# A change to a kernel

A Trainium2 kernel in raw Bass. Each change is traced through the code before it is run; then its result is given, and at the end why.

## The inputs

From the reference program:

~~~python
kernel_name = 'mk_pixart_seq_d1_seqx_r4_8f379d'
~~~

The reference program's inputs, by name, type and shape:

~~~text
x: float32 [8, 512, 256]
cond_1024: float32 [8, 256]
ctx_1024: float32 [8, 64, 256]
L0_xcond_ln_gamma: float32 [256]
L0_xcond_ln_beta: float32 [256]
L0_xcond_Wq: float32 [256, 256]
L0_xcond_Wk: float32 [256, 256]
L0_xcond_Wv: float32 [256, 256]
L0_xcond_router_W: float32 [768, 3]
L0_xcond_router_b: float32 [3]
L0_xcond_e_w1: float32 [3, 768, 512]
L0_xcond_e_b1: float32 [3, 512]
L0_xcond_e_w2: float32 [3, 512, 256]
L0_xcond_e_b2: float32 [3, 256]
L0_xcond_gate_w1: float32 [768, 256]
L0_xcond_gate_b1: float32 [256]
L0_xcond_gate_w2: float32 [256, 256]
L0_xcond_gate_b2: float32 [256]
L0_xcond_out_w: float32 [256, 256]
L0_xcond_out_b: float32 [256]
~~~

## The kernel

This version passes the check below. Parts that the changes do not touch are left out, as marked.

~~~python
from contextlib import ExitStack
import concourse.bass as bass
from concourse import mybir
F32 = mybir.dt.float32
F32R = mybir.dt.float32r
ALU = mybir.AluOpType
ACT = mybir.ActivationFunctionType
AX_X = mybir.AxisListType.X
PART = 128
LN_EPS = 1e-05
SPLIT_PASSES = ((0, 0), (0, 1), (1, 0))
HI, LO = 0, 1
def build(nc, x, cond, ctx, ln_gamma, ln_beta, Wq, Wk, Wv, router_W, router_b,
          e_w1, e_b1, e_w2, e_b2, gate_w1, gate_b1, gate_w2, gate_b2, out_w, out_b, out):
    B, T, H = x.shape
    NP = ctx.shape[1]
    E, _, R = e_w1.shape
    KC = H // PART
    NT = T // PART
    GB = H // PART
# ... lines 21 to 23 left out
    RP = 4
# ... lines 25 to 34 left out
    QUADS = 4
    QROWS = PART // QUADS
    assert QUADS * KC * QROWS == H
# ... lines 38 to 41 left out
    with es:
# ... lines 43 to 46 left out
        xn = sb("xn", [PART, NT, H])
        NJ = T // QROWS
        xq = sb("xq", [PART, NJ, H // QUADS])
        quad = sb("quad", [PART, NJ, H // QUADS])
# ... lines 51 to 55 left out
        VCOLS = [slice(RP + c.start if g else 0, RP + c.stop) for g, c in enumerate(COLS)]
        vw_pair = sb("vw_pair", [PART, 2, VCOL], F32R)
        vw = sb("vw", [PART, 2, VCOL], F32R)
        w2 = sb("w2", [PART, 2, E * EB, H], F32R)
        gw2 = sb("gw2", [PART, 2, GB, H], F32R)
        SC = NP + 2 * RP
# ... lines 62 to 80 left out
        NROWS = NB + 4 * KC + E * KC + B * KC
# ... lines 82 to 85 left out
        cols = sb("cols", [PART, NROWS])
# ... lines 87 to 94 left out
        lb = sb("lb", [8, RP])
        lb_diag = sb("lb_diag", [8, B, RP])
        lb_bc = sb("lb_bc", [PART, B, RP])
# ... lines 98 to 107 left out
        lge = sb("lge", [QROWS, NJ, E])
        ph = sb("ph", [QROWS, RP * NJ])
        phT = sb("phT", [QROWS, RP * NJ])
        ph_et = ph[:, 0:E * NJ].rearrange("p (e j) -> p j e", j=NJ)
        xhat_dram = nc.dram_tensor("xhat_dram", [T, H], F32, kind="Internal").ap()
        prob_dram = nc.dram_tensor("prob_dram", [RP, T], F32, kind="Internal").ap()
        raw = ExitStack()
        w1v = raw.enter_context(nc.sbuf_tensor("w1v", [PART, KC, VCOL], F32))
        vT = raw.enter_context(nc.sbuf_tensor("vT", [PART, KC, B * NP], F32))
        STAGES = 3
        stage = raw.enter_context(nc.sbuf_tensor("stage", [PART, STAGES, KC, 512], F32))
        work = raw.enter_context(nc.sbuf_tensor("work", [PART, 5120], F32))
        ctx_raw = work[:, 0:1024].rearrange("p (t h) -> p t h", t=4)
        pT = work[:, 1024:2048].rearrange("p (k n) -> p k n", k=KC)
        wkT = work[:, 2048:2560].rearrange("p (k n) -> p k n", k=KC)
        gT = work[:, 2560:3072].rearrange("p (k n) -> p k n", k=KC)
        wv_raw = work[:, 3072:3584].rearrange("p (k n) -> p k n", k=KC)
        wq_raw = work[:, 3584:4096].rearrange("p (k n) -> p k n", k=KC)
        wk_raw = work[:, 4096:4608].rearrange("p (k n) -> p k n", k=KC)
        wqT = work[:, 4608:5120].rearrange("p (k n) -> p k n", k=KC)
        acc = work[:, 0:1024].rearrange("p (m t) -> p m t", m=KC)
        tg = work[:, 1024:2048].rearrange("p (m t) -> p m t", m=KC)
        tmp = work[:, 2048:3072].rearrange("p (m t) -> p m t", m=KC)
        p_bc = [work[:, 3072:3584], p_bc12[:, 0, :], p_bc12[:, 1, :]]
        tgp = [p_bc[0], p_bc[E - 1]]
        acc_blocks = acc.rearrange("p m (j b) -> p m j b", b=QROWS)
        tmp_blocks = tmp.rearrange("p m (j b) -> p m j b", b=QROWS)
        ow_in = work[:, 3072:3584].rearrange("p (k n) -> p k n", k=KC)
        ow_raw = work[:, 3584:4096].rearrange("p (k n) -> p k n", k=KC)
        ewT = work[:, 4096:5120].rearrange("p (k n) -> p k n", k=KC)
        raw.close()
        w1v_lo = sb("w1v_lo", [PART, KC, VCOL], F32R)
        vT_lo = sb("vT_lo", [PART, KC, B * NP], F32R)
        HI_STAGE = (None, 2, 0, 1)
        stage_hi = sb("stage_hi", [PART, STAGES, KC, 512], F32R)
        kept = sb("kept", [PART, 3584])
        work_hi = sb("work_hi", [PART, 5120 - 3584], F32R)
        VGATE = VCOLS[0].stop
        w1v_hi = [work_hi[:, 0:KC * VGATE].rearrange("p (k n) -> p k n", k=KC)] \
            + [stage_hi[:, i, :, :] for i in HI_STAGE[1:]]
        vT_hi = work_hi[:, KC * VGATE:KC * VGATE + KC * (B * NP - PART)] \
            .rearrange("p (k n) -> p k n", k=KC)
# ... lines 150 to 155 stand in the diff
        ZBIAS_BANK = (2, 5, 7, 7)
        ZB, AB, MB = (0, 1, 2), (3, 4, 5), (6, 7)
        LAST_BANK = MB[1]
        s_x = sem("s_x")
        s_x1w, s_x1r = sem("s_x1w"), sem("s_x1r")
        s_xhw, s_xhr, s_turn, s_xq = (sem(n) for n in ("s_xhw", "s_xhr", "s_turn", "s_xq"))
        s_pw, s_pbc, s_phc = sem("s_pw"), sem("s_pbc"), sem("s_phc")
        s_rows, s_eb2, s_ctx, s_wk, s_wq, s_wv = (sem(n) for n in ("s_rows", "s_eb2", "s_ctx", "s_wk", "s_wq", "s_wv"))
        s_wr, s_ow, s_owq, s_gw2 = (sem(n) for n in ("s_wr", "s_ow", "s_owq", "s_gw2"))
        s_w1v = [sem(f"s_w1v{c}") for c in range(NG)]
        s_stage = [sem(f"s_stage{i}") for i in range(STAGES)]
        s_dup = [sem(f"s_dup{c}") for c in range(NG)]
        s_out = sem("s_out")
        s_pool0 = sem("s_pool0")
        s_prep = sem("s_prep")
        s_warm = sem("s_warm")
        s_pv = sem("s_pv")
        s_pa = sem("s_pa")
        s_w1hi, s_w1lo = sem("s_w1hi"), sem("s_w1lo")
        s_gwhi, s_gwlo = sem("s_gwhi"), sem("s_gwlo")
        s_zbc = sem("s_zbc")
        s_zb = sem("s_zb")
        s_b2p, s_b2o = sem("s_b2p"), sem("s_b2o")
        s_vwp, s_phi, s_plo = sem("s_vwp"), sem("s_phi"), sem("s_plo")
        s_vhi, s_vlo = sem("s_vhi"), sem("s_vlo")
        s_ewT = sem("s_ewT")
        s_fold, s_fhi, s_flo = sem("s_fold"), sem("s_fhi"), sem("s_flo")
        s_ve, s_rstd, s_xhat = sem("s_ve"), sem("s_rstd"), sem("s_xhat")
        s_xT, s_nf, s_nhi, s_nlo = sem("s_xT"), sem("s_nf"), sem("s_nhi"), sem("s_nlo")
        s_sc, s_d, s_e, s_wc, s_whi, s_wT = (sem(n) for n in ("s_sc", "s_d", "s_e", "s_wc", "s_whi", "s_wT"))
        s_vr, s_lg, s_lgq, s_d3, s_e3, s_ph = (sem(n) for n in ("s_vr", "s_lg", "s_lgq", "s_d3", "s_e3", "s_ph"))
        s_z = sem("s_z")
        s_h = sem("s_h")
        s_hlo = sem("s_hlo")
        s_w2 = sem("s_w2")
        s_acc = sem("s_acc")
        s_comb = sem("s_comb")
        s_tg = sem("s_tg")
        s_gate, s_tgp, s_pair, s_base, s_tgq = (sem(n) for n in ("s_gate", "s_tgp", "s_pair", "s_base", "s_tgq"))
        s_y, s_yq = sem("s_y"), sem("s_yq")
        s_o = sem("s_o")
        s_vc = sem("s_vc")
# ... lines 198 to 215 left out
        def plan(engine, b, j, when):
# ... lines 217 to 219 left out
            for now in at.get(j, ()) if nxt < B else ():
# ... lines 221 to 234 left out
                    "wlo": ((nxt,), {}, {"dve": ["w_lo"]}),
                    "vr": ((of,), {"act": ["vr_copy"]}, {}),
                    "lg": ((of,), {}, {"dve": ["logit_turn", "router_max"]}),
                    "rm": ((of,), {}, {"dve": ["router_max"]}),
                    "px": ((of,), {"act": ["exp_router"]}, {}),
                    "pr": ((of,), {}, {"dve": ["router_prob"]}),
                    "vwp": (((b + 1) // 2, n), {"act": ["pair_hi"], "dve": ["pair_lo"]}, {}),
                    "ewT": ((n,), {}, {"dve": ["ew_turn"]}),
                    "b2": ((), {}, {}),
                    "b2o": ((), {}, {"dve": ["b2_out"]}),
                    "xt": ((nxt,), {}, {"dve": ["x_turn"]}),
                    "fold": ((n,), {"act": ["fold_hi"], "dve": ["fold_lo"]}, {}),
                    "zb": ((n,), {"dve": ["z_bias"]}, {}),
                    "split": ((n,), {}, {"act": ["w1_hi"], "dve": ["w1_lo"]}),
                    "shi": ((n,), {}, {"act": ["w1_hi"]}),
                    "slo": ((n,), {}, {"dve": ["w1_lo"]}),
                    "vsplit": ((n,), {}, {"act": ["v_hi"], "dve": ["v_lo"]}),
                }[name]
                if engine == "pe":
                    steps += [(name, *args)] if when == ("mid" if inner else "pre") and name in PE_STEPS else []
                else:
                    early, late = ("post", "post") if inner and engine == "act" else \
                        ("mid", "mid") if inner else ("pre", "post")
                    steps += [(f, *args) for f in pre.get(engine, []) if when == early]
                    steps += [(f, *args) for f in post.get(engine, []) if when == late]
            if when == "post" and engine == "act" and j == GB + LAG - 1:
                steps.append(("gate_tanh", b))
            if when == "post" and engine == "act" and j == GB + LAG + 1:
                steps.append(("gate_factor", b))
            if when == "post" and engine == "dve":
                if b == 0 and j in FIRST_NORM:
                    steps.append(("stats" if j == FIRST_NORM[0] else "normalise", 1))
                if b >= 1 and j == 3:
                    steps.append(("y_turn", b - 1))
                norm_slots = NORM_SLOTS[b]
                if b + 2 < B and j in norm_slots:
                    steps.append(("stats" if j == norm_slots[0] else "normalise", b + 2))
                if 1 <= b < B - 2 and j == NB - 1:
                    steps.append(("x_turn", b + 2))
                if b == 1 and j == 2:
                    steps.append(("x_turn", 2))
            return steps
        def run_plan(steps, engine, b, j, when):
# ... lines 278 to 286 stand in the diff
            return (s_x1r, 16 * QUADS) if b == TURN0 else (s_xhr, 16 * QUADS * (b - TURN0))
        def quad_rows(v):
            if len(v.shape) == 2:
                return v.rearrange("(q k a) n -> k q a n", k=KC, a=QROWS)
            return v.rearrange("(q k a) -> k q a", k=KC, a=QROWS)
        def quad_cols(m):
            return m.rearrange("p (q k a) -> p k q a", k=KC, a=QROWS)
        small = {"gate_b1": (C_B1, gate_b1.rearrange("(r c) -> r c", c=PART)),
                 "e_b1": (C_B1 + GB, e_b1.rearrange("e (i c) -> (e i) c", c=PART)),
                 "gamma": (C_GAMMA, quad_rows(ln_gamma)),
                 "beta": (C_BETA, quad_rows(ln_beta)),
                 "cond": (C_COND, cond.rearrange("b (i c) -> (b i) c", c=PART)),
                 "gate_b2": (C_GB2, quad_rows(gate_b2)),
                 "out_b": (C_OUTB, quad_rows(out_b))}
        ROW_LOADS = len(small) + 2
        def load_router(eng):
            eng.dma_start(router_rows[0:KC, :].rearrange("k (q c) -> k q c", q=QUADS),
                          router_W[0:H, :].rearrange("(q k a) e -> k q (a e)", k=KC, a=QROWS)).then_inc(s_rows, 16)
            eng.dma_start(router_rows[KC:RK, :], router_W[H:3 * H, :].rearrange("(k p) e -> k (p e)", p=PART))\
                .then_inc(s_rows, 16)
        def load_expert_bias(eng):
            src = e_b2.rearrange("e (q k a) -> k e q a", k=KC, a=QROWS)
            for k in range(KC):
                dst = rows[C_B2 + k * E:C_B2 + (k + 1) * E, :].rearrange("e (q a) -> e q a", a=QROWS)
                eng.dma_start(dst, src[k]).then_inc(s_eb2, 16)
        def load_rows(eng, name):
            first, src = small[name]
            dst = rows[first:first + src.shape[0], :]
            if len(src.shape) == 3:
                dst = dst.rearrange("k (q a) -> k q a", a=QROWS)
            eng.dma_start(dst, src).then_inc(s_rows, 16)
        def quad_view(tokens, q):
            cols = slice(q * (H // QUADS), (q + 1) * (H // QUADS))
            return tokens.rearrange("(j b) h -> b j h", b=QROWS)[:, :, cols]
        def half_tokens(m):
            return slice(m * NJ // KC, (m + 1) * NJ // KC)
        def quad_of(tile, q):
            return tile[q * QROWS:(q + 1) * QROWS, :, :]
        def turn_x(eng, b):
            eng.wait_ge(s_xhat, b + 1)
            if b > TURN0:
                eng.wait_ge(*x_turned(b - 1))
            written, turned = (s_x1w, s_x1r) if b == TURN0 else (s_xhw, s_xhr)
# ... lines 330 to 340 left out
        def _(sp):
# ... lines 342 to 368 left out
            def first_layer(g, part):
                w = gate_w1 if g == 0 else e_w1[g - 1]
                return w[part * H:(part + 1) * H, :]
# ... lines 372 to 375 left out
            def load_staged(kind, g):
# ... lines 377 to 391 left out
                if kind == "w2":
                    dst = stage[:, u % STAGES, :, :].rearrange("p k n -> p (k n)").rearrange(
                        "p (j c) -> p j c", c=H // QUADS)
# ... lines 395 to 476 left out
        def _(pe):
            readers = {}
            def take(i, last_reader=None):
                if i in readers:
                    pe.wait_ge(*readers[i])
                readers[i] = last_reader
                return bank[i]
            def split_product(dst, pairs, first=True, last=True):
                n = len(pairs) * len(SPLIT_PASSES)
                i = 0
                for lhs, rhs in pairs:
                    for a, c in SPLIT_PASSES:
                        mm = pe.matmul(dst, lhs(a), rhs(c), start=first and i == 0, stop=last and i == n - 1)
                        i += 1
                return mm
            def x_transpose(b):
                pe.wait_ge(s_xhat, b + 1)
                for k in range(KC):
                    dst = take(MB[k], (s_nf, KC * b + k + 1))
                    for t in range(NT):
                        mm = pe.transpose(dst[:, t:NT * PART:NT], xhat0[:, t, k * PART:(k + 1) * PART], ident[:, :])
                mm.then_inc(s_xT, 1)
            def scores(b):
                dst = take(MB[0], (s_lgq, b + 1))
# ... lines 501 to 505 left out
                for k in range(KC):
                    pe.wait_ge(s_nlo, KC * b + k + 1)
                    mm = pe.matmul(dst[0:SC, :], qkr[:, HI, k, b, :], nx[:, b % 2, LO, k, :], start=False, stop=False,
                                   skip_group_check=True)
                mm.then_inc(s_sc, 1)
            def logits(b):
                pe.wait_ge(s_wT, b + 1)
                pe.wait_ge(s_vr, b + 1)
                pe.matmul(bank[MB[0]][0:SC, :], vr[:, :], wT[:, b % 2, :], start=False, stop=True,
                          skip_group_check=True).then_inc(s_lg, 1)
            def pair_product(pair, g):
                pe.wait_ge(s_w1v[g], 16)
                done = (s_plo, NG * pair + g + 1)
                dst = take((PAIR_BANK if pair else FIRST_PAIR_BANK)[g], done)
# ... lines 520 to 522 left out
                if pair == 0:
                    for k in range(KC):
                        mm = pe.matmul(dst[:, 0:n], vT[:, k, 0:PART], w1v[:, k, VCOLS[g]],
                                       start=k == 0, stop=k == KC - 1)
                else:
# ... lines 528 to 534 left out
                    mm = split_product(dst[:, 0:n], [(lambda part, k=k: v[part][:, k, :],
                                                      lambda part, k=k: w[part][:, k, :]) for k in range(KC)])
                mm.then_inc(s_vwp, 1)
            def w2_fold(e):
                pe.wait_ge(s_ewT, e + 1)
                pe.wait_ge(s_owq, KC)
                for i in range(EB):
                    if i % 2 == 0:
                        dst = take(MB[i // 2], (s_flo, 2 * e + i // 2 + 1))
                    for k in range(KC):
                        mm = pe.matmul(dst[:, (i % 2) * H:(i % 2 + 1) * H], ewT[:, k, i * PART:(i + 1) * PART],
                                       ow_raw[:, k, :], start=k == 0, stop=k == KC - 1)
                    if i % 2 == 1:
                        mm.then_inc(s_fold, 1)
            def anchor_product(g):
                i, arrived = stage_of("c", g)
                pe.wait_ge(*arrived)
                dst = take(ZBIAS_BANK[g], (s_zb, g + 1))
                for c in range(COUNT[g]):
                    for k in range(KC):
                        mm = pe.matmul(dst[:, c * B:(c + 1) * B], stage[:, i, k, c * PART:(c + 1) * PART],
                                       cols[:, C_COND + k:C_COND + B * KC:KC], start=k == 0, stop=k == KC - 1)
                mm.then_inc(s_zbc, 1)
            def b2_product():
                pe.wait_ge(s_owq, KC)
                pe.wait_ge(s_pv, PV["cols"])
                dst = take(B2_BANK, (s_b2o, 1))
                for m in range(KC):
                    for k in range(KC):
                        mm = pe.matmul(dst[:, m * E:(m + 1) * E], ow_raw[:, k, m * PART:(m + 1) * PART],
                                       cols[:, C_B2 + k * E:C_B2 + (k + 1) * E], start=k == 0, stop=k == KC - 1)
                mm.then_inc(s_b2p, 1)
            steps = {"sc": scores, "lg": logits, "vwp": pair_product,
                     "b2": b2_product, "fold": w2_fold, "zb": anchor_product}
            done = 0
            def prep(name, mm):
                nonlocal done
                done += 1
                assert PREP[name] == done
                mm.then_inc(s_prep, 1)
            def product(name, i, reader, lhs, rhs, n=B * NP, m=PART):
                dst = take(i, reader)
                for k in range(KC):
                    mm = pe.matmul(dst[0:m, 0:n], lhs(k), rhs(k), start=k == 0, stop=k == KC - 1)
                prep(name, mm)
            def turn(name, i, reader, raw):
                dst = take(i, reader)
                for j in range(KC):
                    for k in range(KC):
                        mm = pe.transpose(dst[:, j * H + k:(j + 1) * H:KC], raw[:, k, j * PART:(j + 1) * PART], ident[:, :])
                prep(name, mm)
            def keep_busy(n):
# ... lines 587 to 599 stand in the diff
                for t in range(4):
                    mm = pe.transpose(dst[:, t:4 * PART:4], ctx_raw[:, t, k * PART:(k + 1) * PART], ident[:, :])
# ... lines 602 to 624 stand in the diff
            pe.transpose(dst[:, 0:NROWS], rows, ident[0:NROWS, 0:NROWS])
            for e in range(E):
# ... lines 627 to 636 stand in the diff
            scores(0)
            pe.wait_ge(s_pv, PV["cols"])
            product("lb", 5, (s_pv, PV["lb"]), lambda k: cols[:, C_COND + k:C_COND + B * KC:KC],
                    lambda k: wr[:, 2 * KC + k, :], n=RP, m=B)
            anchor_product(0)
            pe.wait_ge(s_pa, PA["vT1"])
            pair_product(0, 0)
            pair_product(0, 1)
            pe.wait_ge(s_pv, PV["lb"])
            prep("lb_bc", pe.matmul(take(5, (s_pv, PV["lb_bc"]))[:, 0:B * RP], ones8[:, :],
                                    lb_diag[:, :, :].rearrange("p b c -> p (b c)"), start=True, stop=True))
            def first_layer_nx(s):
                b, j = divmod(s, NB)
                g = GROUP_OF[j]
                if b == 0 and j == FIRST[g]:
                    pe.wait_ge(s_w1hi, g + 1)
                    pe.wait_ge(s_w1lo, g + 1)
                if j == 0:
                    pe.wait_ge(s_nlo, KC * (b + 1))
                    pe.wait_ge(s_nhi, KC * (b + 1))
                if s == SLOTS - 1:
                    pe.wait_ge(s_h, 2 * (s - 2))
                dst = (bank[ZB[s % 3]] if s >= 3 else take(ZB[s % 3]))[:, :]
                block = slice(j * PART, (j + 1) * PART)
                split_product(dst, [(lambda part, k=k: w1n[:, part, k, block],
                                     lambda part, k=k: nx[:, b % 2, part, k, :]) for k in range(KC)], last=False)
            def first_layer_evidence(s):
                b, j = divmod(s, NB)
                g = GROUP_OF[j]
                if j == 0:
                    pe.wait_ge(s_wT, b + 1)
                if j == FIRST[g]:
                    pe.wait_ge(s_dup[g], 32 * (b + 1))
                for part in (HI, LO):
                    mm = pe.matmul(bank[ZB[s % 3]][:, :], vw[:, part, RP + j * PART:RP + (j + 1) * PART],
                                   wT[:, b % 2, :], start=False, stop=part == LO)
                mm.then_inc(s_z, 1)
            def second_half(s, m, last_low=False, tokens=slice(0, T)):
                b, j = divmod(s, NB)
                g = GROUP_OF[j]
                c = j - FIRST[g]
                u = 2 * (NG * b + g) + m
                place = AB[u % 3] if tokens.start == 0 else LAST_BANK
                if c == 0:
                    take(place, (s_tg, 2 * b + m + 1) if g == 0 else (s_comb, 2 * (E * b + g - 1) + m + 1))
                o = bank[place][:, :]
                half = slice(m * PART, (m + 1) * PART)
                for i, (w, a) in enumerate(((HI, HI), (LO, HI), (HI, LO)) if last_low else SPLIT_PASSES):
# ... lines 685 to 687 left out
                    mm = pe.matmul(o[:, tokens], lhs, h_tile(s, a)[:, tokens], start=c == 0 and i == 0,
                                   stop=c == COUNT[g] - 1 and i == 2)
                return mm
            def second_layer(s):
# ... lines 692 to 701 left out
                for m in range(KC):
                    mm = second_half(s, m)
                    if m == 0 and c == COUNT[g] - 1:
                        mm.then_inc(s_acc, 1)
                if c == COUNT[g] - 1:
                    mm.then_inc(s_acc, 1)
                else:
                    mm.then_inc(s_w2, 1)
            def last_group():
                for s in range(SLOTS - EB, SLOTS):
                    pe.wait_ge(s_h, 2 * (s + 1))
                    mm = second_half(s, 0, last_low=True)
                mm.then_inc(s_acc, 1)
                for i in range(2):
                    for s in range(SLOTS - EB, SLOTS):
                        mm = second_half(s, 1, tokens=slice(i * T // 2, (i + 1) * T // 2))
                    mm.then_inc(s_acc, 1)
            first_layer_nx(0)
            first_layer_nx(1)
            anchor_product(1)
            pair_product(0, 2)
            for s in range(SLOTS + LAG):
                b, j = divmod(s, NB)
                if s < SLOTS:
                    if s == 0:
                        first_layer_evidence(s)
                        logits(0)
                    run_plan(steps, "pe", b, j, "pre")
                    if s >= EARLY:
                        first_layer_nx(s)
                    run_plan(steps, "pe", b, j, "mid")
                    if s > 0:
                        first_layer_evidence(s)
                if LAG <= s < SLOTS - EB + LAG:
                    second_layer(s - LAG)
            last_group()
        def h_free(eng, s):
            b, j = divmod(s, NB)
            g = GROUP_OF[j]
            if j == FIRST[g] + COUNT[g] - 1:
                eng.wait_ge(s_acc, 2 * (NG * b + g + 1))
            else:
# ... lines 744 to 753 stand in the diff
                    if b >= 2 and k == 0:
                        act.wait_ge(s_z, NB * (b - 1))
                    act.copy(nx[:, b % 2, HI, k, :], nxf[:, k, :]).then_inc(s_nhi, 1)
            def exp(b):
                act.wait_ge(s_d, b + 1)
                act.activation(soft[:, :], soft[:, :], ACT.Exp, scale=H ** -0.5).then_inc(s_e, 1)
            def w_hi(b):
                act.wait_ge(s_wc, b + 1)
                if b >= 2:
                    act.wait_ge(s_z, NB * (b - 1))
                act.copy(wT[0:NP, b % 2, :], wfull[:, :]).then_inc(s_whi, 1)
            def vr_copy(b):
                act.wait_ge(s_dup[0], 32 * (b + 1))
                if b >= 1:
                    act.wait_ge(s_lg, b)
                act.copy(vr[:, NP:SC].rearrange("p (a c) -> p a c", a=2), vw[:, :, 0:RP]).then_inc(s_vr, 1)
            def exp_router(b):
                act.wait_ge(s_d3, b + 1)
                act.activation(lge[:, :, :], lg[:, :, 0:E], ACT.Exp).then_inc(s_e3, 1)
            def pair_hi(pair, g):
                act.wait_ge(s_vwp, NG * pair + g + 1)
                if pair >= 1:
                    act.wait_ge(s_dup[g], 32 * 2 * pair)
                src = bank[(PAIR_BANK if pair else FIRST_PAIR_BANK)[g]]
                act.copy(vw_pair[:, HI, VCOLS[g]], src[:, 0:VCOLS[g].stop - VCOLS[g].start]).then_inc(s_phi, 1)
            def fold_hi(e):
                for i in range(2):
                    act.wait_ge(s_fold, 2 * e + i + 1)
                    act.copy(w2[:, HI, e * EB + 2 * i:e * EB + 2 * i + 2, :].rearrange("p i h -> p (i h)"),
                             bank[MB[i]][:, :]).then_inc(s_fhi, 1)
            def gate_tanh(b):
                if b == 0:
                    act.wait_ge(s_b2o, 1)
                else:
                    act.wait_ge(s_base, KC * b)
                for m in range(KC):
                    u = 2 * NG * b + m
                    act.wait_ge(s_acc, u + 1)
                    act.activation(tg[:, m, :], bank[AB[u % 3]][:, :], ACT.Tanh, scale=0.5,
                                   bias=gb2_half[:, m:m + 1]).then_inc(s_tg, 1)
            def gate_factor(b):
                for m in range(KC):
                    act.wait_ge(s_tg, KC * b + m + 1)
                    act.activation(tg[:, m, :], tg[:, m, :], ACT.Copy, bias=1.0).then_inc(s_gate, 1)
            def w1_hi(g):
                i, arrived = stage_of("n", g)
                act.wait_ge(*arrived)
                act.copy(w1n[:, HI, :, COLS[g]], stage[:, i, :, 0:COUNT[g] * PART]).then_inc(s_w1hi, 1)
            def v_hi(n):
                if n == NG:
                    act.copy(vT_hi, vT[:, :, PART:]).then_inc(s_vhi, 1)
                    return
                if n == 0:
                    act.wait_ge(s_fold, 2 * E)
                else:
                    act.wait_ge(*{("n", 3): (s_w1lo, NG), ("c", 3): (s_zbc, NG), ("w2", 2): (s_ewT, E)}[
                        [p for i, p in enumerate(staged) if i % STAGES == HI_STAGE[n]][-1]])
                act.copy(w1v_hi[n], w1v[:, :, VCOLS[n]]).then_inc(s_vhi, 1)
            steps = {"v_hi": v_hi, "nx_hi": nx_hi, "exp": exp, "w_hi": w_hi, "vr_copy": vr_copy, "exp_router": exp_router,
                     "pair_hi": pair_hi, "fold_hi": fold_hi, "gate_tanh": gate_tanh, "gate_factor": gate_factor,
                     "w1_hi": w1_hi}
            def prep(name, dst, i):
                act.wait_ge(s_prep, PREP[name])
                act.copy(dst, bank[i][:, :]).then_inc(s_pa, 1)
            def keys_hi(i):
# ... lines 819 to 831 stand in the diff
            prep("vT0", vT[:, 0, :], 2)
            w1_hi(0)
            prep("vT1", vT[:, 1, :], 3)
            pair_hi(0, 0)
            exp(0)
            pair_hi(0, 1)
            w1_hi(1)
            act.wait_ge(s_gw2, 16)
            for k in range(GB):
                act.copy(gw2[:, HI, k, :].rearrange("p (m q a) -> p m q a", m=KC, a=QROWS), quad_cols(gw2_raw[:, k, :]))\
                   .then_inc(s_gwhi, 1)
            w_hi(0)
            vr_copy(0)
            pair_hi(0, 2)
            for s in range(SLOTS):
                b, j = divmod(s, NB)
                run_plan(steps, "act", b, j, "pre")
                if b == 0 and j == FIRST[GROUP_OF[j]]:
                    act.wait_ge(s_zb, GROUP_OF[j] + 1)
                if s == 1:
                    act.wait_ge(s_gwlo, GB)
                act.wait_ge(s_z, s + 1)
                if s >= 2:
                    act.wait_ge(s_hlo, s - 1)
                z = bank[ZB[s % 3]][:, :]
                act.activation(hf[:, s % 2, :], z, ACT.Silu, bias=zb[:, j, b:b + 1]).then_inc(s_h, 1)
                if HRING <= s < SLOTS - 1:
                    h_free(act, s - HRING)
                act.activation(h_tile(s, HI), z, ACT.Silu, bias=zb[:, j, b:b + 1]).then_inc(s_h, 1)
                run_plan(steps, "act", b, j, "post")
            for m in range(KC):
                act.wait_ge(s_o, KC * (B - 1) + m + 1)
                for q in range(QUADS // 2, QUADS):
                    act.dma_start(quad_view(out[B - 1], q)[:, half_tokens(m), :],
                                  quad_of(xq, q)[:, half_tokens(m), :]).then_inc(s_out, 16)
        @blk.vector
        def _(dve):
            chain = 0
            def link(ins):
                nonlocal chain
                chain += 1
                ins.then_inc(s_vc, 1)
                dve.wait_ge(s_vc, chain)
            def stats_of(b):
                dve.wait_ge(s_x, 16 * (b + 1))
                for t in range(NT):
                    ins = dve.bn_stats(stats[:, t, :], xn[:, t, :])
                link(ins)
                for t in range(NT):
                    ins = dve.bn_aggr(mv[:, t, :], stats[:, t, :])
                link(ins)
# ... lines 883 to 885 left out
            def normalise(b):
# ... lines 887 to 889 left out
                for t in range(NT):
                    src, dst = xn[:, t, :], xn[:, t, :]
                    if b < TURN0:
                        src = quad_cols(src)
                        dst = xhat0[:, t, :].rearrange("p (k q a) -> p k q a", k=KC, a=QROWS)
                    ins = dve.tensor_scalar(dst, src, mv[:, t, 0:1], rstd[:, t:t + 1], ALU.subtract, ALU.mult)
                ins.then_inc(s_xhat, 1)
            def affine(b, k, src):
                dve.tensor_scalar(nxf[:, k, :], src, cols[:, C_GAMMA + k:C_GAMMA + k + 1],
                                  cols[:, C_BETA + k:C_BETA + k + 1], ALU.mult, ALU.add).then_inc(s_nf, 1)
            def nx_full(b):
                dve.wait_ge(s_xT, b + 1)
                if b >= 1:
                    dve.wait_ge(s_nhi, KC * b)
                    dve.wait_ge(s_nlo, KC * b)
                for k in range(KC):
                    affine(b, k, bank[MB[k]][:, :])
# ... lines 907 to 929 left out
            def score_max(b):
                dve.wait_ge(s_sc, b + 1)
                link(dve.transpose(soft[:, :], bank[MB[0]][0:NP, :]))
# ... lines 933 to 951 left out
            def logit_turn(b):
                dve.wait_ge(s_lg, b + 1)
                dve.transpose(soft[0:QROWS, :], bank[MB[0]][NP:NP + QROWS, :]).then_inc(s_lgq, 1)
            def router_max(b):
# ... lines 956 to 959 left out
                link(dve.tensor_tensor(lg[:, :, :], lg[:, :, :],
                                       lb_bc[0:QROWS, b, :].unsqueeze(1).broadcast_to([QROWS, NJ, RP]), ALU.add))
# ... lines 962 to 974 left out
            def pair_lo(pair, g):
                dve.wait_ge(s_phi, NG * pair + g + 1)
                src = bank[(PAIR_BANK if pair else FIRST_PAIR_BANK)[g]]
# ... lines 978 to 986 left out
            def fold_lo(e):
                for i in range(2):
                    dve.wait_ge(s_fhi, 2 * e + i + 1)
                    blocks = slice(e * EB + 2 * i, e * EB + 2 * i + 2)
                    dve.tensor_tensor(w2[:, LO, blocks, :].rearrange("p i h -> p (i h)"), bank[MB[i]][:, :],
# ... lines 992 to 998 left out
            def z_bias(g):
                blocks = slice(FIRST[g], FIRST[g] + COUNT[g])
                dve.wait_ge(s_zbc, g + 1)
                dve.tensor_tensor(zb[:, blocks, :],
                                  bank[ZBIAS_BANK[g]][:, 0:COUNT[g] * B].rearrange("p (j b) -> p j b", b=B),
                                  cols[:, C_B1 + FIRST[g]:C_B1 + FIRST[g] + COUNT[g]].unsqueeze(2)
                                  .broadcast_to([PART, COUNT[g], B]), ALU.add).then_inc(s_zb, 1)
            def b2_out():
                dve.tensor_scalar(gb2_half[:, :], cols[:, C_GB2:C_GB2 + KC], 0.5, None, ALU.mult)
                dve.wait_ge(s_b2p, 1)
                dve.tensor_tensor(b2o[:, :, :], bank[B2_BANK][:, 0:KC * E].rearrange("p (m e) -> p m e", e=E),
                                  cols[:, C_OUTB:C_OUTB + KC].unsqueeze(2).broadcast_to([PART, KC, E]),
# ... lines 1011 to 1013 left out
                dve.wait_ge(s_vhi, VSPLIT[name])
                if n == NG:
                    src, lo, hi = vT[:, :, PART:], vT_lo[:, :, PART:], vT_hi
                else:
                    dve.wait_ge(s_vwp, n + 1)
                    src, lo, hi = w1v[:, :, VCOLS[n]], w1v_lo[:, :, VCOLS[n]], w1v_hi[n]
                dve.tensor_tensor(lo, src, hi.bitcast(F32), ALU.subtract).then_inc(s_vlo, 1)
            steps = {"v_lo": v_lo, "stats": stats_of, "normalise": normalise, "x_turn": x_turn, "y_turn": y_turn,
                     "nx_lo": nx_lo,
                     "score_max": score_max, "weights": weights, "w_lo": w_lo, "logit_turn": logit_turn, "router_max": router_max,
                     "router_prob": router_prob, "pair_lo": pair_lo, "ew_turn": ew_turn, "fold_lo": fold_lo, "w1_lo": w1_lo,
                     "z_bias": z_bias, "b2_out": b2_out}
            done = 0
            def prep(name, ins):
                nonlocal done
                done += 1
                assert PV[name] == done
                ins.then_inc(s_pv, 1)
            def prep_copy(name, dst, i, n=512):
                dve.wait_ge(s_prep, PREP[name])
                prep(name, dve.tensor_copy(dst, bank[i][:, 0:n]))
            def keys_lo(i):
                dve.wait_ge(s_pa, PA[f"qk{i}"])
                src = bank[i][:, :].rearrange("p (b n) -> p b n", b=B)
                prep(f"qk{i}", dve.tensor_tensor(qkr[:, LO, i, :, 0:NP], src, qkr[:, HI, i, :, 0:NP].bitcast(F32),
                                                 ALU.subtract))
            def gate_lo():
                for k in range(GB):
                    dve.wait_ge(s_gwhi, k + 1)
                    hi, lo = (gw2[:, part, k, :].rearrange("p (m q a) -> p m q a", m=KC, a=QROWS) for part in (HI, LO))
                    dve.tensor_tensor(lo, quad_cols(gw2_raw[:, k, :]), hi.bitcast(F32), ALU.subtract)                       .then_inc(s_gwlo, 1)
            dve.memset(warm.bitcast(F32), 0.0).then_inc(s_warm, 1)
            dve.memset(ones8[:, :], 1.0)
            dve.memset(ph[:, :], 0.0)
            dve.memset(vr[:, :].bitcast(F32), 0.0)
            link(dve.memset(lb[:, :], 0.0))
            prep_copy("wkT", wkT.rearrange("p k n -> p (k n)"), 0)
            prep_copy("pT0", pT[:, 0, :], 2)
            stats_of(0)
            dve.wait_ge(s_prep, PREP["cols"])
            dve.wait_ge(s_pool0, 3)
            dve.tensor_copy(cols[:, :], bank[5][:, 0:NROWS])
# ... lines 1056 to 1065 stand in the diff
            dve.wait_ge(s_wr, 16)
            dve.wait_ge(s_prep, PREP["lb"])
            link(dve.tensor_tensor(lb[:, 0:E], bank[5][0:8, 0:E], rb_bc[:, :], ALU.add))
            dve.wait_ge(s_pool0, 2)
            prep("lb", dve.tensor_tensor(lb_diag[:, :, :], ident[0:8, 0:B].unsqueeze(2).broadcast_to([8, B, RP]),
                                         lb[:, :].unsqueeze(1).broadcast_to([8, B, RP]), ALU.mult))
            pair_lo(0, 0)
            z_bias(0)
            prep_copy("lb_bc", lb_bc[:, :, :].rearrange("p b c -> p (b c)"), 5, B * RP)
            weights(0)
            pair_lo(0, 1)
            w_lo(0)
            z_bias(1)
            w1_lo(1)
            logit_turn(0)
            pair_lo(0, 2)
            gate_lo()
            def expert(b, g, m, dst, weight):
                u = 2 * (NG * b + g) + m
                dve.wait_ge(s_acc, u + 1)
                dve.scalar_tensor_tensor(dst[:, m, :], bank[AB[u % 3]][:, :], b2o[:, m, g - 1:g], weight,
                                         ALU.add, ALU.mult).then_inc(s_comb, 1)
            def first_expert(b, m):
                if b == 0:
                    dve.wait_ge(s_b2o, 1)
                dve.wait_ge(s_pbc, 32 * (b + 1))
                expert(b, 1, m, acc, p_bc[0])
            def second_expert(b, m):
                if b == B - 1:
                    dve.wait_ge(s_tgq, m + 1)
                expert(b, 2, m, tmp, tg[:, m, :] if b == B - 1 else p_bc[1])
            def third_expert(b, m):
                dve.wait_ge(s_tgp, KC * b + m + 1)
                dve.wait_ge(s_pair, KC * b + m + 1)
                expert(b, E, m, tmp, tgp[m])
            def add_base(b):
                for m in range(KC):
                    dve.wait_ge(s_base, KC * b + m + 1)
                    dve.wait_ge(s_comb, 2 * (E * b + E - 1) + m + 1)
                    dve.tensor_tensor(acc[:, m, :], acc[:, m, :], tmp[:, m, :], ALU.add).then_inc(s_y, 1)
            def last_turn(src):
                link(dve.transpose(quad_blocks, src))
# ... lines 1108 to 1118 left out
            def last_expert():
                b = B - 1
                u = 2 * (NG * b + E)
                for i, (m, js) in enumerate(((0, slice(0, NJ)), (1, half_tokens(0)), (1, half_tokens(1)))):
# ... lines 1123 to 1126 left out
                    link(dve.scalar_tensor_tensor(acc[:, m, tokens], bank[place][:, tokens], b2o[:, m, E - 1:E],
                                                  tgp[m][:, tokens], ALU.add, ALU.mult))
                    link(dve.transpose(quad_blocks[:, m, js, :], acc_blocks[:, m, js, :]))
                    ins = dve.tensor_tensor(xq_blocks[:, m, js, :], xq_blocks[:, m, js, :], quad_blocks[:, m, js, :],
                                            ALU.add)
                    if m == 0:
                        link(ins)
                    else:
                        ins.then_inc(s_o, 1)
# ... lines 1136 to 1173 left out
        def _(pool):
# ... lines 1175 to 1214 left out
            pool.wait_ge(s_pv, PV["cols"])
# ... lines 1216 to 1224 left out
            pool.wait_ge(s_pv, PV["qk1"])
            pool.dma_start(gw2_raw, gate_w2.rearrange("(k p) n -> p k n", p=PART)).then_inc(s_gw2, 16)
            pool.wait_ge(s_prep, PREP["vT1"])
# ... lines 1228 to 1230 left out
            pool.wait_ge(s_prep, PREP["wqT"])
            for k in range(KC):
                pool.tensor_copy(ow_raw[:, k, :].rearrange("p (m q a) -> p m q a", m=KC, a=QROWS),
                                 quad_cols(ow_in[:, k, :])).then_inc(s_owq, 1)
# ... lines 1235 to 1271 left out
~~~

## The check

Each version is built for the chip and then run in the instruction-level simulator with its race detector on. The run must end, and the outputs must be finite and agree with the reference within bounds. A version can fail by a data race, a semaphore race, a deadlock, NaN or inf, wrong values, a read of memory that it has not written, or a refusal by the build. The simulator fills memory that was never written with NaN and refuses most reads of bytes that still belong to an earlier tile. The race detector takes semaphore waits and drains, with what follows from them, as order. Queue order serves between TensorE's matmuls and transposes, except in the row-tile case below; on another engine it does not order a compute instruction's write after an earlier compute instruction's read, whatever the distance. It also counts as data races, when nothing orders them, two engines on one PSUM bank and 32-partition quadrant, reads included; two matmuls from different row tiles of one tiling mode into one bank and quadrant; and two Pool instructions in which different Q7 cores both read or both write the same 16 partitions, the cores being counted from each operand's start partition. A wait on an engine's compute instruction covers its earlier compute instructions. Most reads of SBUF or PSUM bytes last written under another tensor's name are refused, padding included.

## Change 1, to the kernel above

~~~diff
--- before.py
+++ after.py
@@ -150,6 +150,7 @@
         VSPLITS = ("w1v1", "w1v3", "w1v2", "w1v0", "vT")
         VSPLIT = {n: i + 1 for i, n in enumerate(VSPLITS)}
         bank = [es.enter_context(nc.psum_tensor(f"bank{i}", [PART, 512], F32)) for i in range(8)]
+        GT_BANK = (4, 6)
         PAIR_BANK = (7, 7, 7, 7)
         FIRST_PAIR_BANK = (4, 3, 7, 7)
         B2_BANK = 6
@@ -278,9 +279,9 @@
             for name, *args in plan(engine, b, j, when):
                 steps[name](*args)
         PREP = {n: i + 1 for i, n in enumerate(
-            ("wkT", "wqT", "pT0", "pT1", "gT", "qk0", "cols", "qk1", "vT0", "vT1", "lb", "lb_bc"))}
+            ("wkT", "wqT", "pT0", "pT1", "gT0", "gT1", "cols", "qk0", "qk1", "vT0", "vT1", "lb", "lb_bc"))}
         PV = {n: i + 1 for i, n in enumerate(("wkT", "pT0", "cols", "qk0", "qk1", "lb", "lb_bc"))}
-        PA = {n: i + 1 for i, n in enumerate(("wqT", "pT1", "gT", "qk0", "qk1", "vT0", "vT1"))}
+        PA = {n: i + 1 for i, n in enumerate(("wqT", "pT1", "gT0", "gT1", "qk0", "qk1", "vT0", "vT1"))}
         def x_written(b):
             return (s_x1w, 16) if b == TURN0 else (s_xhw, 16 * (b - TURN0))
         def x_turned(b):
@@ -587,13 +588,13 @@
                 for _ in range(n):
                     pe.matmul(bank[7][:, 0:2 * PART], warm[:, 0:PART], warm, start=True, stop=True)
             pe.wait_ge(s_warm, 1)
-            keep_busy(12)
+            keep_busy(11)
             pe.wait_ge(s_pool0, 2)
             pe.wait_ge(s_wk, 16)
             turn("wkT", 0, (s_pv, PV["wkT"]), wk_raw)
             pe.wait_ge(s_wq, 16)
             turn("wqT", 1, (s_pa, PA["wqT"]), wq_raw)
-            keep_busy(3)
+            keep_busy(2)
             pe.wait_ge(s_ctx, 16)
             for k in range(KC):
                 dst = take(2 + k, (s_pv, PV["pT0"]) if k == 0 else (s_pa, PA["pT1"]))
@@ -602,23 +603,18 @@
                 prep(f"pT{k}", mm)
             pe.wait_ge(s_pv, PV["wkT"])
             pe.wait_ge(s_pa, PA["wqT"])
-            dst = take(4, (s_pa, PA["gT"]))
             for j in range(KC):
+                dst = take(GT_BANK[j], (s_pa, PA[f"gT{j}"]))
                 for k in range(KC):
-                    mm = pe.matmul(dst[:, j * H:(j + 1) * H], wkT[:, k, j * PART:(j + 1) * PART], wqT[:, k, :],
+                    mm = pe.matmul(dst[:, 0:H], wkT[:, k, j * PART:(j + 1) * PART], wqT[:, k, :],
                                    start=k == 0, stop=k == KC - 1)
-            prep("gT", mm)
-            keep_busy(3)
+                prep(f"gT{j}", mm)
             def keys(i):
                 product(f"qk{i}", i, (s_pv, PV[f"qk{i}"]),
                         lambda j: gT[:, j, i * PART:(i + 1) * PART], lambda j: pT[:, j, :])
             def values(j):
                 product(f"vT{j}", 2 + j, (s_pa, PA[f"vT{j}"]), lambda k: wv_raw[:, k, j * PART:(j + 1) * PART],
                         lambda k: pT[:, k, :])
-            pe.wait_ge(s_pa, PA["gT"])
-            pe.wait_ge(s_pv, PV["pT0"])
-            pe.wait_ge(s_pa, PA["pT1"])
-            keys(0)
             pe.wait_ge(s_rows, 16 * ROW_LOADS)
             pe.wait_ge(s_eb2, 16 * KC)
             dst = take(5, (s_pv, PV["cols"]))
@@ -627,10 +623,13 @@
                 mm = pe.transpose(dst[:, NROWS + e * RK:NROWS + (e + 1) * RK], router_rows[:, e:E * PART:E],
                                   ident[0:RK, 0:RK])
             prep("cols", mm)
+            pe.wait_ge(s_pv, PV["pT0"])
+            pe.wait_ge(s_pa, PA["gT1"])
+            keys(0)
             keys(1)
+            x_transpose(0)
             pe.wait_ge(s_wv, 16)
             values(0)
-            x_transpose(0)
             values(1)
             pe.wait_ge(s_pv, PV["qk1"])
             pe.wait_ge(s_pool0, 7)
@@ -744,10 +743,15 @@
                 eng.wait_ge(s_w2, s + 1 - (NG * b + g))
         @blk.scalar
         def _(act):
+            early = ("gate_b1", "e_b1")
+            for name in early:
+                load_rows(act, name)
             act.dma_start(ctx_raw, ctx.rearrange("b q h -> (b q) h").rearrange("(p t) h -> p t h", p=PART))\
                .then_inc(s_ctx, 16)
+            load_router(act)
             for name in small:
-                load_rows(act, name)
+                if name not in early:
+                    load_rows(act, name)
             def nx_hi(b):
                 for k in range(KC):
                     act.wait_ge(s_nf, KC * b + k + 1)
@@ -819,13 +823,11 @@
                 act.wait_ge(s_prep, PREP[f"qk{i}"])
                 act.copy(qkr[:, HI, i, :, 0:NP], bank[i][:, :].rearrange("p (b n) -> p b n", b=B)).then_inc(s_pa, 1)
             prep("wqT", wqT.rearrange("p k n -> p (k n)"), 1)
-            load_router(act)
             prep("pT1", pT[:, 1, :], 3)
-            act.wait_ge(s_prep, PREP["gT"])
             for j in range(KC):
-                ins = act.copy(gT[:, j, :].rearrange("p (k q a) -> p k q a", k=KC, a=QROWS),
-                               quad_cols(bank[4][:, j * H:(j + 1) * H]))
-            ins.then_inc(s_pa, 1)
+                act.wait_ge(s_prep, PREP[f"gT{j}"])
+                act.copy(gT[:, j, :].rearrange("p (k q a) -> p k q a", k=KC, a=QROWS),
+                         quad_cols(bank[GT_BANK[j]][:, 0:H])).then_inc(s_pa, 1)
             keys_hi(0)
             keys_hi(1)
             nx_hi(0)
@@ -1056,10 +1058,10 @@
             prep("cols", dve.tensor_copy(wr[:, :, 0:E],
                                          bank[5][:, NROWS:NROWS + E * RK].rearrange("p (e k) -> p k e", k=RK)))
             normalise(0)
+            dve.wait_ge(s_pv, PV["cols"])
+            nx_full(0)
             keys_lo(0)
             keys_lo(1)
-            dve.wait_ge(s_pv, PV["cols"])
-            nx_full(0)
             nx_lo(0)
             w1_lo(0)
             score_max(0)
~~~

### Trace

1. The diff, hunk by hunk.
- Hunk 1: adds `GT_BANK = (4, 6)`. Bank 6 is also `B2_BANK` and `MB[0]`.
- Hunk 2: renumbers. `PREP`: wkT 1, wqT 2, pT0 3, pT1 4, gT0 5, gT1 6, cols 7, qk0 8, qk1 9, vT0 10, vT1 11, lb 12, lb_bc 13. `PA`: wqT 1, pT1 2, gT0 3, gT1 4, qk0 5, qk1 6, vT0 7, vT1 8. `PV` is unchanged.
- Hunk 3: `keep_busy` counts drop from 12 to 11 and from 3 to 2 (bank 7).
- Hunk 4: the gT product goes to bank 4 (j=0) and bank 6 (j=1), columns `0:H`, with one `prep` each. One `keep_busy(3)`, three waits and `keys(0)` leave this place.
- Hunk 5: after `prep("cols")` come waits on `PV["pT0"]` and `PA["gT1"]`, then `keys(0)`, `keys(1)`, `x_transpose(0)`, `values(0)`, `values(1)`.
- Hunk 6: ScalarE issues its DMAs in a new order; `load_router` moves up (`s_rows`, `s_ctx`).
- Hunk 7: two gT copies on ScalarE, each with its own wait and its own `s_pa` increment.
- Hunk 8: VectorE runs the `cols` wait and `nx_full(0)` before `keys_lo(0)` and `keys_lo(1)`.

2. Shapes. `wkT` is 512 columns over `k=KC`, and `MB` has two banks indexed by k, so KC = 2 and H = 256. `dst[:, 0:H]` is 256 fp32 values, inside one bank. Each j now opens its own group in its own bank with `start=k == 0`. ScalarE reads PSUM and writes `gT` in SBUF, which is legal. `GT_BANK[j]` has exactly the two entries j needs.

3. Do the `s_prep` increments match the new numbering? TensorE order: `turn("wkT")` 1, `turn("wqT")` 2, pT0 3, pT1 4, gT0 5, gT1 6, cols 7, `keys(0)` 8, `keys(1)` 9, `values(0)` 10, `values(1)` 11, lb 12, lb_bc 13. Each `assert PREP[name] == done` holds. On VectorE the `prep` order stays wkT, pT0, cols, qk0, qk1, lb, lb_bc; `nx_full` calls no `prep`, so the `PV` assertions hold.

4. Does `s_pa` count as `PA` says? ScalarE increments: wqT 1, pT1 2, the gT copies 3 and 4, `keys_hi(0)` 5, `keys_hi(1)` 6, vT0 7, vT1 8. This agrees. Only ScalarE increments `s_pa` in the printed lines, and all printed waits use the names.

5. Bank 6, first use. `take(6, (s_pa, 4))` finds no earlier entry in `readers`, and the earlier TensorE work uses banks 7, 0, 1, 2, 3 and 4. TensorE writes it and increments `s_prep` to 6; ScalarE waits `PREP["gT1"]` = 6 and copies. The next writer is `x_transpose(0)`: `take(MB[0], ...)` finds `readers[6] = (s_pa, 4)` and waits. The explicit `pe.wait_ge(s_pa, PA["gT1"])` has passed already. The write after read is closed twice over.

6. Are ScalarE and TensorE on one bank at once during the gT step? ScalarE reads bank 4 after `s_prep >= 5` while TensorE writes bank 6, then bank 5 for `cols`. The banks differ. The next write to bank 4 is `pair_product(0, 0)`, whose `take(4, ...)` waits `(s_pa, 3)`. VectorE reads bank 5 after `PREP["cols"]` = 7, possibly while ScalarE reads bank 6: again different banks.

7. The removed block held three waits. `PA["gT"]` is replaced by `PA["gT1"]` = 4, and `PV["pT0"]` is reissued. `PA["pT1"]` = 2 is dropped, but `s_pa >= 4` can only be reached after increments 1 to 4, which cover the copies of `pT[:, 1, :]` and both halves of `gT`. So `keys(0)` reads written data. `keys(0)` takes bank 0 behind `(s_pv, 1)` and `keys(1)` takes bank 1 behind `(s_pa, 1)`. The gT matmuls still sit behind `PV["wkT"]` and `PA["wqT"]`.

8. Can the new order deadlock? VectorE: `stats_of(0)`, wait `s_prep >= 7`, `cols` copies (`s_pv` 3), `normalise(0)` (`s_xhat` 1), `s_pv >= 3`, then `nx_full(0)` waits `s_xT >= 1`. TensorE reaches `x_transpose(0)` after `keys(1)`. Its needs on the way: `s_rows`, `s_eb2`, `s_pv >= 2`, `s_pa >= 4`, `s_xhat >= 1`. None depends on `keys_lo`. ScalarE reaches 4 with only `s_prep >= 6`. The wait `pe.wait_ge(s_pv, PV["qk1"])` comes after `values(1)`, hence after `s_xT` is raised. VectorE then runs `keys_lo(0)` on `s_pa >= 5` and `keys_lo(1)` on `s_pa >= 6`; `keys_hi` needs `s_prep` 8 and 9 only. ScalarE's `nx_hi(0)` needs `s_nf` 1 and 2, now earlier. The waits inside `stats_of` and `normalise` (lines 883 to 889) are left out; `normalise(0)` keeps its place after the `cols` step. The printed waits form no cycle.

9. `nx_full(0)` in its new place. It reads banks 6 and 7 after `s_xT >= 1`, raised by the last transpose; the Trainium skill ("TensorE: Matmul & The Clock Gate") states that matmuls finish in program order, so both banks are complete. ScalarE's read of bank 6 precedes it through `s_pa >= 4`, the transposes and `s_xT`. It reads `cols`, written by an earlier VectorE copy; `dve.wait_ge(s_pv, PV["cols"])` moved along with it and covers that copy. Meanwhile TensorE writes banks 2 and 3, and ScalarE reads banks 0 and 1. The next write to bank 6, in `scores(0)`, waits `(s_nf, 1)` through `take`.

10. Did the old place of `nx_full(0)` after `keys_lo` order anything? `nx_hi(0)` used to follow `keys_lo` through `s_nf`; it touches `nx` and `nxf`, and `keys_lo` touches `qkr` and banks 0 and 1. ScalarE's following reads are banks 2 and 3. `keys_lo(i)` reads bank i only after `keys_hi(i)` has finished with it. Later TensorE writes to banks 0 and 1 follow the `PV["qk1"]` wait. The write to `nxf` for b = 0 is its first printed one; whether `nxf` shares bytes with another tensor is in lines left out.

11. ScalarE's DMAs. `s_rows` still gets 7 row loads and 2 router loads, 9 × 16 = 144 = `16 * ROW_LOADS`, and TensorE waits for the full total, so issue order does not matter. `load_router` formerly came after the wait on `PREP["wqT"]`; it now issues at the start and writes `router_rows`, whose allocation is left out. The `rows` loads already issued without a wait. `router_rows` is not among the printed views of `work`.

12. Pool waits on `PREP["wqT"]`, `PREP["vT1"]`, `PV["cols"]` and `PV["qk1"]` go by name. `ow_raw` overlays `wq_raw`, whose last reader is `turn("wqT")`, still at value 2. The `keep_busy` counts touch only bank 7, which `x_transpose(0)` overwrites later in TensorE's own queue.

13. Weighing. The counts agree, the dropped `pT1` wait is implied, and the printed waits leave no cycle. The riskiest new access is the reuse of bank 6: ScalarE reads gT1 there and `x_transpose(0)` overwrites it, closed by `pe.wait_ge(s_pa, PA["gT1"])` and by the wait in `take`. What remains open lies in unprinted lines: the allocation of `router_rows` and `nxf`, and the waits inside `stats_of` and `normalise`. The forecast is a pass.

Verdict before the run: it passes the check (chance of passing: 88 in 100).

### Result

The version passed the check.

## Why change 1 passed

A near version failed with a data race:

~~~text
PsumBankConflict: PSUM bank conflict (core 0): Activation READ(bank4) and the earlier PE WRITE(bank4) both use PSUM bank 4, partitions 0-31, and nothing orders them: the earlier instruction is PE instruction #33 and engine Activation is only synchronized with PE instructions through #31.
Prior Instruction I-506 :  PE Matmult out=[dt.float32@bank4_set+256:[[512, 128], [1, 256]]] in=[dt.float32@work_set+4864:[[5120, 128], [1, 256]], dt.float32@work_set+2432:[[5120, 128], [1, 128]]] start_tensor_calc=False stop_tensor_calc=True tile_size=(128, 128) tile_position=(0, 0)  update:S[s_prep]++1
[cut]
~~~

From that version to this one:

~~~diff
--- before.py
+++ after.py
@@ -151,4 +151,5 @@
         VSPLIT = {n: i + 1 for i, n in enumerate(VSPLITS)}
         bank = [es.enter_context(nc.psum_tensor(f"bank{i}", [PART, 512], F32)) for i in range(8)]
+        GT_BANK = (4, 6)
         PAIR_BANK = (7, 7, 7, 7)
         FIRST_PAIR_BANK = (4, 3, 7, 7)
@@ -603,8 +604,8 @@
             pe.wait_ge(s_pv, PV["wkT"])
             pe.wait_ge(s_pa, PA["wqT"])
-            dst = take(4, (s_pa, PA["gT1"]))
             for j in range(KC):
+                dst = take(GT_BANK[j], (s_pa, PA[f"gT{j}"]))
                 for k in range(KC):
-                    mm = pe.matmul(dst[:, j * H:(j + 1) * H], wkT[:, k, j * PART:(j + 1) * PART], wqT[:, k, :],
+                    mm = pe.matmul(dst[:, 0:H], wkT[:, k, j * PART:(j + 1) * PART], wqT[:, k, :],
                                    start=k == 0, stop=k == KC - 1)
                 prep(f"gT{j}", mm)
@@ -827,5 +828,5 @@
                 act.wait_ge(s_prep, PREP[f"gT{j}"])
                 act.copy(gT[:, j, :].rearrange("p (k q a) -> p k q a", k=KC, a=QROWS),
-                         quad_cols(bank[4][:, j * H:(j + 1) * H])).then_inc(s_pa, 1)
+                         quad_cols(bank[GT_BANK[j]][:, 0:H])).then_inc(s_pa, 1)
             keys_hi(0)
             keys_hi(1)
~~~

Splitting the gT step lets ScalarE copy the first half after `act.wait_ge(s_prep, PREP[f"gT{j}"])` at value 5, while TensorE still runs the two matmuls of j = 1. The deciding rule comes from the Trainium skill, "PSUM — Partial Sum Buffer": two engines on one bank and quadrant collide even on disjoint columns.

The near version kept both halves in bank 4. I-506 writes `bank4_set+256` from `work_set+4864` (4608 + 256, `wqT[:, 1, :]`) and `work_set+2432` (2048 + 256 + 128, `wkT` at k = 1, j = 1), so it is the last matmul of the second half, #33. ScalarE was synchronized through #31, two instructions earlier, the last matmul of j = 0, so its read is the j = 0 copy; the j = 1 copy waits for the `s_prep` increment of #33 itself. The original kernel also shared bank 4, but copied only after one wait that covered all four matmuls.

`GT_BANK = (4, 6)` with `take(GT_BANK[j], ...)` keeps the version right: ScalarE reads bank 4 while TensorE writes bank 6. The reuse of bank 6 by `x_transpose(0)` follows `pe.wait_ge(s_pa, PA["gT1"])`, value 4. The result comes from the simulator; on the chip neither version is shown (not run).

The trace in hindsight. Step 6 decided it: ScalarE reads bank 4 at `s_prep >= 5` while TensorE writes bank 6, which is the very overlap that failed in the near version. Steps 5 and 7 closed the reuse of bank 6 and the dropped `PA["pT1"]` wait through `s_pa >= 4`. Three steps rested on left-out lines: step 8 on the waits inside `stats_of` and `normalise`, step 10 on the allocation of `nxf`, and step 11 on the allocation of `router_rows`. The pass settles these for the simulator: no deadlock, and no race from the earlier `nx_full(0)` or `load_router(act)`.

To carry over. When one wait after a set of matmuls is split so that an engine evacuates each part of a PSUM result early, check that the part being read lies in a different bank or quadrant from the part TensorE is still writing, since different columns do not suffice. Then check that the next writer of any newly borrowed bank waits for its reader.
